# A change to a kernel

A Trainium2 kernel in raw Bass. Each change is traced through the code before it is run; then its result is given, and at the end why.

## The inputs

From the reference program:

~~~python
kernel_name = 'mk_adj_resnorm_d1_adj_r2_e34f85'
_drawn_inputs = setup_inputs
def setup_inputs(seed: int=0):
    np.random.seed(seed)
    _w = jnp.asarray
    def _rec_inputs():
        import jax
        import jax.numpy as jnp
        _gk = jax.random.key(seed)
        x = 7.22e-05 + 1 * jax.random.normal(jax.random.fold_in(_gk, 1), (8, 1024, 256), jnp.float32)
        _a = jax.random.bernoulli(jax.random.fold_in(_gk, 2), 0.00390625, (1024, 1024))
        _a = jnp.logical_or(_a, jnp.swapaxes(_a, -1, -2))
        _a = jnp.logical_or(_a, jnp.eye(1024, dtype=bool))
        _af = _a.astype(jnp.float32)
        _af = _af * jax.random.uniform(jax.random.fold_in(_gk, 3), (1024, 1024), jnp.float32, 0.05, 0.00390622)
        adj = _af
        return (x, adj)
    x, adj = _rec_inputs()
    def _L0_gnn_setup():
        import jax, jax.numpy as jnp
        import numpy as np
        B, N, D, T = (64, 128, 256, 3)
        def _lin(v, W, b):
            return jnp.einsum('...i,oi->...o', v, W) + b
        key = jax.random.key(seed)
        ks = jax.random.split(key, 12)
        s2 = 1.0 / np.sqrt(2 * D)
        s1 = 1.0 / np.sqrt(D)
        return {'x': jax.random.normal(ks[0], (B, N, D), jnp.float32), 'in_mat': jax.random.uniform(ks[1], (N, N), jnp.float32) / N, 'out_mat': jax.random.uniform(ks[2], (N, N), jnp.float32) / N, 'w3_w': jax.random.normal(ks[3], (D, 2 * D), jnp.float32) * s2, 'w3_b': jnp.zeros((D,), jnp.float32), 'u3_w': jax.random.normal(ks[4], (D, D), jnp.float32) * s1, 'u3_b': jnp.zeros((D,), jnp.float32), 'w4_w': jax.random.normal(ks[5], (D, 2 * D), jnp.float32) * s2, 'w4_b': jnp.zeros((D,), jnp.float32), 'w5_w': jax.random.normal(ks[6], (D, 2 * D), jnp.float32) * s2, 'w5_b': jnp.zeros((D,), jnp.float32), 'u5_w': jax.random.normal(ks[7], (D, D), jnp.float32) * s1, 'u5_b': jnp.zeros((D,), jnp.float32)}
    _L0_gnn_all = _L0_gnn_setup()
    _L0_gnn_in = {k: v for k, v in _L0_gnn_all.items() if k in ('w3_w', 'w3_b', 'u3_w', 'u3_b', 'w4_w', 'w4_b', 'w5_w', 'w5_b', 'u5_w', 'u5_b')}
    del _L0_gnn_all
    return {'x': x, 'adj': adj, 'L0_gnn_w3_w': _L0_gnn_in['w3_w'], 'L0_gnn_w3_b': _L0_gnn_in['w3_b'], 'L0_gnn_u3_w': _L0_gnn_in['u3_w'], 'L0_gnn_u3_b': _L0_gnn_in['u3_b'], 'L0_gnn_w4_w': _L0_gnn_in['w4_w'], 'L0_gnn_w4_b': _L0_gnn_in['w4_b'], 'L0_gnn_w5_w': _L0_gnn_in['w5_w'], 'L0_gnn_w5_b': _L0_gnn_in['w5_b'], 'L0_gnn_u5_w': _L0_gnn_in['u5_w'], 'L0_gnn_u5_b': _L0_gnn_in['u5_b']}
def setup_inputs(seed=0):
    import zlib
    import numpy as np
    out = dict(_drawn_inputs(seed))
    spreads = {'L0_gnn_w3_b': (0.0, 0.46),
     'L0_gnn_u3_b': (0.0, 0.407),
     'L0_gnn_w4_b': (0.0, 0.8),
     'L0_gnn_w5_b': (0.0, 0.1),
     'L0_gnn_u5_b': (0.0, 0.1)}
    factors = {'L0_gnn_w3_w': 2.983, 'L0_gnn_w4_w': 7.184}
    for name, (base, spread) in spreads.items():
        noise = np.random.default_rng([zlib.crc32(name.encode()), seed]).standard_normal(out[name].shape)
        drawn = base * np.exp(spread * noise) if base else spread * noise
        out[name] = jnp.asarray(drawn.astype(out[name].dtype))
    for name, factor in factors.items():
        out[name] = (out[name] * factor).astype(out[name].dtype)
    return out
~~~

## The kernel

This version passes the check below. Parts that the changes do not touch are left out, as marked.

~~~python
from contextlib import ExitStack
import concourse.bass as bass
from concourse import mybir
F32 = mybir.dt.float32
F32R = mybir.dt.float32r
ALU = mybir.AluOpType
ACT = mybir.ActivationFunctionType
P = 128
STEPS = 3
EPS = 1e-5
DMA = 16
EXCHANGE = 16 * DMA
FIRST, HOME = 16512, 17920
STREAM, S3, A12, S4 = (0, 0), (0, 1), (1, 0), (1, 1)
TILE = {"B11": 0, "T4": 0, "B21": 1, "T3": 1, "T2": 2, "T1": 3, "B22": 4}
MOVING = ((2, 3), (1, 4))
SPLIT = ("w4", "w5")
# ... lines 18 to 20 left out
def gnn_program(nc, x, adj, w3_w, w3_b, u3_w, u3_b, w4_w, w4_b, w5_w, w5_b, u5_w, u5_b, out):
    B, N, D = x.shape
    Q, SQ = 4, 32
    KT = N // P
    DT = D // P
    CH = 512
    CHUNKS = N // CH
    TAIL = CH // P
    KC = KT // 2
# ... lines 30 to 32 left out
    with ExitStack() as ctx:
# ... lines 34 to 54 left out
        with nc.sbuf_tensor("adj_whole", [P, 2, 2, KC, CHUNKS, CH], F32) as adj_whole:
            pass
        adj_ops = sb("adj_ops", [P, 2, 2, KC, CHUNKS, CH], F32R)
        with nc.sbuf_tensor("adjT", [P, KT, CHUNKS, CH], F32) as adjT:
# ... lines 59 to 64 left out
        with nc.sbuf_tensor("weight_rows", [P, 4, 2 * CH], F32) as weight_rows:
# ... lines 66 to 69 left out
        h_nodes = sb("h_nodes", [P, Q, DT, KT, SQ])
        with nc.sbuf_tensor("weight_sums", [P, KT, D], F32R) as weight_sums_in:
# ... lines 72 to 76 left out
        saved_S4 = nc.dram_tensor("saved_S4", [P, 2, KC, CH], F32, kind="Internal").ap()
        saved_sums = nc.dram_tensor("saved_sums", [P, KT * D], F32, kind="Internal").ap()
# ... lines 79 to 83 left out
        held_1, held_2, held_5 = (held[:, i, :] for i in range(3))
        def sums_of(t, w, low):
            i = 2 * SPLIT.index(w) + low
            return t.rearrange("p k d -> p (k d)")[:, i * 4 * P:(i + 1) * 4 * P]
        def first_sums(w, low):
            return sums_of(h_nodes[:].rearrange("p i a k d -> p i (a k d)"), w, low)
        def halves_of(t):
            return [t.rearrange("p a b -> p (a b)")[:, i * N:(i + 1) * N] for i in range(2)]
        adj_row = halves_of(rbuf[:]) + halves_of(h_nodes[:].rearrange("p i a k d -> p i (a k d)"))
        adj_row += halves_of(x_res[:]) + halves_of(hT[1][:].rearrange("p r a n -> p r (a n)"))
        w_row = {w: weight_rows[:, i, :].rearrange("p (a i) -> p a i", a=DT) for i, w in enumerate(("w3", "w4", "w5"))}
# ... lines 95 to 105 left out
        s_S4 = sem("S4_saved_or_loaded")
        s_sums = sem("weight_sums_ready")
        s_sums_hi = sem("weight_sums_hi_ready")
        s_sums_lo = sem("weight_sums_lo_ready")
        s_sums_saved = sem("weight_sums_saved")
        s_sums_in = sem("weight_sums_loaded")
# ... lines 112 to 114 left out
        s_w_whole = sem("weights_kept_whole")
# ... lines 116 to 136 left out
        s_S_lo = sem("adj_sums_lo_ready")
# ... lines 138 to 141 left out
        s_w_lo = sem("weights_lo_ready")
# ... lines 143 to 171 left out
        s_op_lo = {m: sem(f"{m}_lo_ready") for m in TILE}
        s_T = {m: sem(f"{m}_whole") for m in ("T1", "T2", "T4", "T3")}
# ... lines 174 to 209 left out
        def exchanged(a):
            return h_nodes[:, :, a, :, :].rearrange("p i k d -> p k i d")
# ... lines 212 to 226 left out
        def whole_home(q):
            return adj_ops[:, q[0], :, :, q[1], :].bitcast(F32)
        def D_part(m, low):
            return home(S4, low)[:, m - 1, :]
        def D_whole(m):
            return adj_whole[:, S4[0], 1, m - 1, S4[1], :]
        def kept_V(low):
            return adj_whole[:, S4[0], low, 0, S4[1], :]
# ... lines 235 to 253 left out
        def last_h(c, a):
            i = 2 * c + a
            return h_nodes[:].rearrange("p i a k d -> p (i a k d)")[:, i * CH:(i + 1) * CH]
# ... lines 257 to 264 left out
        def turns(eng, turn):
            turn(0, 0, first=True)
# ... lines 267 to 272 left out
        def kind(pos, first, last):
            return (pos == 0 and not first) or pos == POS - 1, pos in (0, POS - 1), not (last and pos == POS - 1)
        block = ctx.enter_context(nc.Block())
        @block.sync
        def _(sp):
            def nat(t, n):
                rows = t[n:n + 1, :, :] if isinstance(n, int) else t[bass.ds(n, 1), :, :]
                return rows.rearrange("b (k p) d -> p (b k) d", p=P)
            def load_adj(j):
                sp.dma_start(adj_row[j], adj[j * P:(j + 1) * P, :]).then_inc(s_adj[j], DMA)
            def load_x_in(n):
                sp.dma_start(x_in[:], nat(x, n)).then_inc(s_xin, DMA)
            def load_x_res(n):
                sp.dma_start(x_res[:], nat(x, n)).then_inc(s_xres, DMA)
            def exchange_to_nodes(done, n, moved):
                for c in range(CHUNKS):
                    sp.wait_ge(done, nth(n, c))
                    for r in (2 * c, 2 * c + 1):
                        for i in range(Q):
                            sp.dma_start(h_nodes[r * SQ:(r + 1) * SQ, i, :, :, :].rearrange("p a k d -> p (a k d)"),
                                         rbuf[i * SQ:(i + 1) * SQ, r, :]).then_inc(moved, DMA)
            def exchange_to_features(i_h, blocks, n):
                for half_ in range(2):
                    sp.wait_ge(s_blocks, nth(n, half_))
                    for i in (2 * half_, 2 * half_ + 1):
                        for r in range(Q):
                            sp.dma_start(hT[i_h][i * SQ:(i + 1) * SQ, r, :, :].rearrange("p a n -> p (a n)"),
                                         blocks[r * SQ:(r + 1) * SQ, i, :]).then_inc(s_prep, DMA)
            for j in range(KC):
                load_adj(j)
            x_0 = nat(x, 0)
            sp.dma_start(x_in[:, 0:KC, :], x_0[:, 0:KC, :]).then_inc(s_x_half, DMA)
            sp.dma_start(x_in[:, KC:KT, :], x_0[:, KC:KT, :]).then_inc(s_xin, DMA)
            for j in range(KC, KT):
                load_adj(j)
            for w, src in (("w3", w3_w), ("w4", w4_w), ("w5", w5_w), ("u3", u3_w), ("u5", u5_w)):
                sp.dma_start(w_row[w], src.rearrange("(a p) i -> p a i", p=P)).then_inc(s_w, DMA)
            exchange_to_features(0, rbuf, 0)
            sp.wait_ge(s_nat_lo, 2)
            load_x_in(1)
# ... lines 313 to 320 stand in the diff
                final, fresh, prepare = kind(pos, first, last)
                n = 2 * p - 1 if pos == 0 else 2 * p
                if not first:
# ... lines 324 to 329 stand in the diff
                if final:
                    exchange_to_nodes(s_fblocks, n, s_fin)
                if fresh and prepare:
                    exchange_to_features(1 - i, x_res[:].rearrange("p (i k) d -> p i (k d)", i=Q), g + 1)
                elif not fresh:
                    exchange_to_nodes(s_blocks, g + 1, s_prep)
                if final and prepare:
                    sp.wait_ge(s_prep, EXCHANGE * (g + 2))
                    load_x_res(n)
# ... lines 339 to 352 stand in the diff
                    sp.dma_start(whole_home(S4), saved_S4).then_inc(s_S4, DMA)
                if pos == POS - 2 and not last:
                    load_x_in(2 * p + 2)
                if pos == POS - 2 and last:
                    for c in range(CHUNKS):
                        for h in range(2):
                            sp.dma_start(last_tiles(c, h), last_rows(x, c, h)).then_inc(s_xin, DMA)
                if pos == POS - 1 and not last:
                    sp.wait_ge(s_op_lo["B22"], g + 1)
                    load_x_in(2 * p + 3)
            turns(sp, turn)
            for c in range(CHUNKS):
                sp.wait_ge(s_out, B)
                if c == 1:
                    sp.wait_ge(s_end_out, 1)
                for h in range(2 - c):
                    sp.dma_start(last_rows(out, c, h), last_tiles(c, h)).then_inc(s_end_stored, DMA)
            sp.wait_ge(s_end_stored, DMA * 2 * CHUNKS)
            sp.wait_ge(s_stored, DMA * (B - 1))
        @block.gpsimd
        def _(pool):
            nc.gpsimd.memset(ident[:], 0.0).then_inc(s_ident0, 1)
            nc.gpsimd.memset(minus_half[:], -0.5).then_inc(s_half, 1)
            pool.wait_ge(s_ident0, 1)
            nc.gpsimd.affine_select(out=ident[:], in_=ident[:], compare_op=ALU.not_equal, fill=1.0, base=0,
                                    pattern=[[-1, P]], channel_multiplier=1).then_inc(s_ident, 1)
            for i, b in enumerate((w3_b, u3_b, w4_b, w5_b, u5_b)):
                pool.dma_start(bias_row[i * DT:(i + 1) * DT, :], b.rearrange("(a p) -> a p", p=P)).then_inc(s_b, DMA)
            nc.gpsimd.memset(large_home[:], 0.0).then_inc(s_res_free, 1)
            pool.wait_ge(s_half, 1)
            def rows(m, ks):
                pool.wait_ge(s_var, m + 1)
                nc.gpsimd.tensor_tensor(rstd[:, ks], var_eps[:, ks], minus_half[:, ks], ALU.pow).then_inc(s_rstd, 1)
                pool.wait_ge(s_mean, m + 1)
                pool.wait_ge(s_rstd, m + 1)
                nc.gpsimd.tensor_tensor(shift[:, ks], minus_mean[:, ks], rstd[:, ks], ALU.mult).then_inc(s_shift, 1)
            def normalise_and_store(n):
                rows(n, slice(0, KT))
# ... lines 391 to 408 left out
        def _(pe):
            def product(ps, stationary, moving_, opens=True, closes=True, continues=False, outs=range(DT)):
                for a in outs:
                    todo = [(s, m) for k, (m_hi, m_lo) in enumerate(moving_)
                            for s, m in ((stationary(0, k, a), m_hi), (stationary(1, k, a), m_hi),
                                         (stationary(0, k, a), m_lo))]
                    for n, (s, m) in enumerate(todo):
# ... lines 416 to 418 left out
            def block_product(ps, m, hi, lo, adds=False):
                node = tiles[:, TILE[m]]
                for k in range(KC):
                    cols = slice(k * P, (k + 1) * P)
                    for n, (low, mov) in enumerate(((0, hi), (1, hi), (0, lo))):
# ... lines 424 to 426 left out
            def quarter(ps, w, m, moving_, opens=True):
                block = {1: (1, 0), 2: (0, 0), 4: (0, 1)}
                total = {5: 0, 6: 1, 7: 2, 3: 3}
                def stationary(low):
# ... lines 431 to 433 left out
                    return sums_of(weight_sums_in[:], w, low)[:, total[m] * P:(total[m] + 1) * P]
                for n, (low, mov) in enumerate(((0, 0), (1, 0), (0, 1))):
# ... lines 436 to 442 left out
            def S_block(ps, c, a, opens):
                for k in range(DT):
                    for n, (w_, low) in enumerate(((w_hi, 0), (w_lo, 0), (w_hi, 1))):
# ... lines 446 to 455 left out
            def half_A(c, h, ks=range(KT)):
                def cols(t):
                    return t.rearrange("p (r h n) -> p h r n", r=2, h=2)[:, h]
                for k in ks:
                    K, kt = divmod(k, KC)
                    for a in range(DT):
                        node = tiles[:, 2 * K + a, :, kt * P:(kt + 1) * P]
                        mov = adj_ops[:, K, :, kt, c, :]
                        for n, (s, m) in enumerate(((0, 0), (1, 0), (0, 1))):
# ... lines 465 to 480 left out
            def weight_turn(s, ws):
                for i, w in enumerate(ws):
# ... lines 483 to 521 left out
            def turn(p, pos, first=False, last=False):
                g = POS * p + pos
                prepare = kind(pos, first, last)[2]
                def block_products():
                    pe.wait_ge(s_cand, nth4(g - 1, 0, 0))
                    pe.wait_ge(s_A11, DMA * g)
                    pe.wait_ge(s_op_lo["B11"], g)
                    block_product(X, "B11", home(STREAM, 0), home(STREAM, 1)).then_inc(s_P[1], 1)
                    pe.wait_ge(s_cand, nth4(g - 1, 0, 1))
                    pe.wait_ge(s_op_lo["B21"], g)
                    block_product(Z, "B21", home(A12, 0), home(A12, 1)).then_inc(s_P[2], 1)
                    pe.wait_ge(s_S_lo, 4)
                    pe.wait_ge(s_held1, g)
                    pe.wait_ge(s_op_lo["T2"], g)
                    block_product(X, "T2", S2_hi, S2_lo, adds=True).then_inc(s_P[6], 1)
                    pe.wait_ge(s_cand, nth4(g - 1, 1, 0))
                    pe.wait_ge(s_op_lo["T1"], g)
                    block_product(Y, "T1", S1_hi, S1_lo).then_inc(s_P[5], 1)
                    pe.wait_ge(s_held2, g)
                    pe.wait_ge(s_op_lo["T3"], g)
                    block_product(X, "T3", home(S3, 0), home(S3, 1), adds=True).then_inc(s_P[7], 1)
                    pe.wait_ge(s_held5, g)
                    pe.wait_ge(s_op_lo["B22"], g)
                    pe.wait_ge(s_S4, DMA * (1 + 4 * p + max(pos - 1, 0)))
                    block_product(Y, "B22", home(S4, 0), home(S4, 1), adds=True).then_inc(s_P[3], 1)
                    pe.wait_ge(s_C22, g)
                    pe.wait_ge(s_A22, DMA * (g + 1))
                    pe.wait_ge(s_op_lo["T4"], g)
# ... lines 550 to 572 left out
                def V_from_h(c):
                    ps = slot[c]
                    for k in range(DT):
                        pe.wait_ge(s_rh_lo, nth4(g, c, k))
                        for a in range(DT):
                            for n, (s, low) in enumerate(((w_hi, 0), (w_lo, 0), (w_hi, 1))):
# ... lines 579 to 587 left out
                def split_weights():
# ... lines 589 to 594 left out
                    pe.wait_ge(s_sums_in, DMA * (p + 1))
# ... lines 596 to 637 left out
                if first:
# ... lines 639 to 669 left out
            for p in range(PAIRS):
                for pos in range(POS):
                    turn(p, pos, first=p == pos == 0, last=p == PAIRS - 1 and pos > 0)
        @block.scalar
        def _(act):
            def copy(dst, src):
                return nc.scalar.activation(dst, src, ACT.Copy)
            def normalise(m, t, rows):
                act.wait_ge(s_shift, m + 1)
                for k in rows:
                    row = nc.scalar.activation(t[:, k, :], t[:, k, :], ACT.Identity, scale=rstd[:, k:k + 1],
                                               bias=shift[:, k:k + 1])
                row.then_inc(s_out, 1)
            def adj_hi(j):
                for h in range(2):
                    act.wait_ge(s_adjT, 2 * j + h + 1)
                    copy(first_columns(0, j, h), turned(j, h)).then_inc(s_adj_hi, 1)
            def adj_whole(j):
                for h in range(2):
                    act.wait_ge(s_adj_lo, 2 * j + h + 1)
                    copy(whole_columns(j, h), turned(j, h)).then_inc(s_adj_f, 1)
            def first_nodes_hi(K, loaded):
                act.wait_ge(loaded, DMA)
                copy(tiles[:, 2 * K:2 * K + 2, 0, :].rearrange("p a (k f) -> p k a f", k=KC),
                     x_in[:, K * KC:(K + 1) * KC, :].rearrange("p k (a f) -> p k a f", a=DT)).then_inc(s_nat_hi, 1)
            def weight_hi(s, n, ws):
                act.wait_ge(s_wT, n)
                for k, w in enumerate(ws):
                    last = copy(w_hi[w][:].rearrange("p a o -> p (a o)"), slot[s][:, k, :])
                last.then_inc(s_w_hi, 1)
            for j in range(KC):
                adj_hi(j)
            first_nodes_hi(0, s_x_half)
            first_nodes_hi(1, s_xin)
            adj_whole(2)
            adj_whole(3)
            adj_whole(1)
            for j in range(KC, KT):
                adj_hi(j)
                if j % 2:
                    adj_whole(j - 1)
                    adj_whole(j)
            weight_hi(2, 1, ("u3", "w4"))
# ... lines 713 to 721 stand in the diff
                g = POS * p + pos
                i = pos % 2
                final, fresh, prepare = kind(pos, first, last)
                n = 2 * p - 1 if pos == 0 else 2 * p
                def C_hi(c, a, src):
                    copy(agg[:, c, 0, a, :], src).then_inc(s_C_hi[c][a], 1)
                def h_hi(c):
                    copy(like_h(moving(c, 0)), chunk(i, c)).then_inc(s_h_hi, 1)
                def r(c):
                    act.wait_ge(s_R, nth(g, c))
                    if first:
                        act.wait_ge(s_prep, EXCHANGE)
                    elif final:
                        act.wait_ge(s_fin, EXCHANGE * (n + 1))
                    else:
                        act.wait_ge(s_prep, EXCHANGE * (g + 2))
                    for a in range(DT):
                        gate = nc.scalar.activation(gates(c)[:, a, :], slot[2 + c][:, a, :], ACT.Sigmoid,
                                                    bias=bias[:, 1, a:a + 1])
                    gate.then_inc(s_r, 1)
                def z(c):
                    act.wait_ge(s_Z, nth(g, c))
                    for a in range(DT):
                        gate = nc.scalar.activation(slot[2 + c][:, a, :], slot[2 + c][:, a, :], ACT.Sigmoid,
                                                    bias=bias[:, 0, a:a + 1])
                    gate.then_inc(s_z, 1)
                def rh_hi(c):
                    act.wait_ge(s_rh, nth(g, c))
                    if prepare:
                        act.wait_ge(s_Va, nth(g, c))
                    else:
                        act.wait_ge(s_S, nth(g - 1, c))
                    for k in range(DT):
                        copy(rh_part(c, 0, not prepare)[:, k, :], gates(c)[:, k, :]).then_inc(s_rh_hi, 1)
                def candidate(c, a):
                    return nc.scalar.activation(gates(c)[:, a, :], slot[c][:, a, :], ACT.Tanh, bias=bias[:, 2, a:a + 1])
                def last_candidate(c):
# ... lines 759 to 763 left out
                def tile_of_S_free(c):
                    if first:
# ... lines 766 to 768 left out
                def B11_hi():
                    if first:
# ... lines 771 to 777 left out
                    copy(operand("B11", 0), natural(0, 0, fresh)).then_inc(s_op_hi["B11"], 1)
                def T1_T2_hi():
                    tile_of_S_free(0)
                    act.wait_ge(s_T["T1"], g + 1)
                    copy(tiles[:, TILE["T1"], 0, :], held_1).then_inc(s_op_hi["T1"], 1)
                    act.wait_ge(s_T["T2"], g + 1)
                    copy(tiles[:, TILE["T2"], 0, :], held_2).then_inc(s_op_hi["T2"], 1)
                def B21_B22_hi():
                    tile_of_S_free(1)
                    copy(operand("B21", 0), natural(1, 0, fresh)).then_inc(s_op_hi["B21"], 1)
                    copy(operand("B22", 0), natural(1, 1, fresh)).then_inc(s_op_hi["B22"], 1)
                def first_half():
                    for c in range(CHUNKS):
# ... lines 791 to 793 left out
                        if c == 0:
                            weight_hi(2, 3, ("u5",))
                            copy(bias_in[:].rearrange("p b a -> p (b a)"), slot[2][:, 1, 0:5 * DT]
# ... lines 797 to 802 left out
                    copy(home(S3, 0), S3_f).then_inc(s_S_hi, 1)
                    act.wait_ge(s_bias, 3)
                def S4_S1_hi():
                    act.wait_ge(s_A22, DMA)
                    act.wait_ge(s_S_f, 4)
                    copy(home(S4, 0), S4_f).then_inc(s_S_hi, 1)
                    act.wait_ge(s_S_lo, 1)
                    copy(S1_hi, S1_f).then_inc(s_S_hi, 1)
                def S2_hi_():
                    act.wait_ge(s_S_lo, 2)
                    copy(S2_hi, S2_f).then_inc(s_S_hi, 1)
                def half():
                    act.wait_ge(s_P[1], g)
                    act.wait_ge(s_op_lo["T1"], g)
                    act.wait_ge(s_T["T2"], g)
                    copy(held_1, X).then_inc(s_held1, 1)
                    act.wait_ge(s_T["T4"], g)
                    copy(tiles[:, TILE["T4"], 0, :], held_5).then_inc(s_op_hi["T4"], 1)
                    act.wait_ge(s_P[2], g)
                    act.wait_ge(s_T["T3"], g)
                    copy(tiles[:, TILE["T3"], 0, :], held_2).then_inc(s_op_hi["T3"], 1)
                    act.wait_ge(s_P[6], g)
                    act.wait_ge(s_op_lo["T3"], g)
                    copy(held_2, X).then_inc(s_held2, 1)
# ... lines 827 to 834 left out
                    act.wait_ge(s_op_lo["T4"], g)
                    copy(held_5, Y).then_inc(s_held5, 1)
# ... lines 837 to 849 left out
                def D_hi(m):
                    copy(D_part(m, 0), D_whole(m)).then_inc(s_D_hi, 1)
                def split_hi():
# ... lines 853 to 859 left out
                    copy(RZ, RX).then_inc(s_kept, 1)
# ... lines 861 to 863 left out
                    copy(RW, RY).then_inc(s_kept, 1)
# ... lines 865 to 869 left out
                    copy(VZ, VX).then_inc(s_kept, 1)
                def split_gates():
# ... lines 872 to 878 left out
                    copy(kept_R6, RX).then_inc(s_kept, 1)
                    act.wait_ge(s_split, nth_split(k, "V5"))
                    copy(VW, VY).then_inc(s_kept, 1)
# ... lines 882 to 884 left out
                    copy(kept_R7, RX).then_inc(s_kept, 1)
                    act.wait_ge(s_split, nth_split(k, "V6"))
                    copy(kept_V(0), VX).then_inc(s_kept, 1)
# ... lines 888 to 893 left out
                    copy(kept_V(1), VX).then_inc(s_kept, 1)
                    T1_T2_hi()
                    act.wait_ge(s_Z, nth(g, 0))
                    rh_hi(0)
                    z(0)
                    B21_B22_hi()
                    act.wait_ge(s_Z, nth(g, 1))
                    rh_hi(1)
                    z(1)
                    for c in range(CHUNKS):
                        act.wait_ge(s_V, nth(g, c))
                        for a in range(DT):
                            candidate(c, a).then_inc(s_cand, 1)
                if first:
                    first_half()
                else:
                    half()
                if splits(pos):
                    split_gates()
                    return
                if prepare and not first:
                    B11_hi()
                    T1_T2_hi()
                r(0)
                if first:
                    S4_S1_hi()
                    r(1)
                    S2_hi_()
                    z(0)
                    rh_hi(0)
                    B11_hi()
                    B21_B22_hi()
                    T1_T2_hi()
                elif prepare:
                    B21_B22_hi()
                    r(1)
                    z(0)
                    rh_hi(0)
# ... lines 932 to 937 stand in the diff
                            candidate(c, a).then_inc(s_cand, 1)
                else:
                    rh_hi(0)
                    r(1)
                    rh_hi(1)
                    z(0)
                    last_candidate(0)
                    z(1)
                    last_candidate(1)
            turns(act, turn)
            normalise(B - 1, x_in, range(TAIL))
            act.wait_ge(s_end_out, 1)
            act.dma_start(last_rows(out, 1, 1), last_tiles(1, 1)).then_inc(s_end_stored, DMA)
        @block.vector
        def _(dve):
            def lo(dst, src, hi):
                return nc.vector.tensor_tensor(dst, src, hi.bitcast(F32), ALU.subtract)
            def add(dst, one, other):
                return nc.vector.tensor_tensor(dst, one, other, ALU.add)
            def sub(dst, one, other):
                return nc.vector.tensor_tensor(dst, one, other, ALU.subtract)
            def adj_lo(j):
                for h in range(2):
                    dve.wait_ge(s_adj_hi, 2 * j + h + 1)
                    lo(first_columns(1, j, h), turned(j, h), first_columns(0, j, h)).then_inc(s_adj_lo, 1)
            def by_blocks(t):
                return t.rearrange("p (b d) -> p b d", d=SQ)
            def blocks_of_x(half_, blocks):
                x_v = x_in[:].rearrange("p k (a i d) -> p i a k d", a=DT, i=Q)
                out_v = blocks.rearrange("p i (a k q) -> p i a k q", a=DT, k=KT)
                for i in (2 * half_, 2 * half_ + 1):
                    t = nc.vector.transpose(out_v[:, i], x_v[:, i])
                t.then_inc(s_blocks, 1)
            def blocks_of_h(i, c, g, done):
                dve.wait_ge(s_h, nth(g, c))
                nc.vector.transpose(by_blocks(gates(c).rearrange("p r n -> p (r n)")),
                                    by_blocks(hT[i][:, 2 * c:2 * c + 2, :, :].rearrange("p r a n -> p (r a n)"))
                                    ).then_inc(done, 1)
            def first_nodes_lo(K):
                dve.wait_ge(s_nat_hi, K + 1)
                at = [tiles[:, 2 * K:2 * K + 2, low, :].rearrange("p a (k f) -> p k a f", k=KC) for low in range(2)]
                lo(at[1], x_in[:, K * KC:(K + 1) * KC, :].rearrange("p k (a f) -> p k a f", a=DT), at[0]
                   ).then_inc(s_nat_lo, 1)
            def row0_whole():
                for h in range(2):
                    add(whole_columns(0, h), first_columns(0, 0, h).bitcast(F32), first_columns(1, 0, h).bitcast(F32)
                        ).then_inc(s_row0_f, 1)
            for j in range(KC):
                adj_lo(j)
            first_nodes_lo(0)
            first_nodes_lo(1)
            blocks_of_x(0, rbuf[:])
            blocks_of_x(1, rbuf[:])
            for j in range(KC, KT):
                adj_lo(j)
                if j == KC + 1:
                    row0_whole()
            dve.wait_ge(s_w, 5 * DMA)
            for w in ("w3", "w4", "w5"):
                add(w_row[w][:, :, 0:D], w_row[w][:, :, 0:D], w_row[w][:, :, D:2 * D]).then_inc(s_wsum, 1)
            dve.wait_ge(s_wsum, 3)
            sub(w_row["dz"][:, :, 0:D], w_row["w3"][:, :, 0:D], w_row["w4"][:, :, 0:D]).then_inc(s_wdiff, 1)
            def weight_sums(k, whole):
                dve.wait_ge(s_w_whole, k + 1)
                A11, A12, A21, A22 = (whole[:, it, ot * P:(ot + 1) * P] for ot in range(DT) for it in (1, 0))
                S1_w, S2_w, S3_w, S4_w = (first_sums(SPLIT[k], 1)[:, i * P:(i + 1) * P] for i in range(4))
                add(S1_w, A21, A22).then_inc(s_sums, 1)
                sub(S3_w, A11, A21).then_inc(s_sums, 1)
                dve.wait_ge(s_sums, 4 * k + 2)
                sub(S2_w, S1_w, A11).then_inc(s_sums, 1)
                dve.wait_ge(s_sums, 4 * k + 3)
                sub(S4_w, A12, S2_w).then_inc(s_sums, 1)
            def weight_sums_lo(k):
                dve.wait_ge(s_sums_hi, k + 1)
                low = first_sums(SPLIT[k], 1)
# ... lines 1013 to 1020 stand in the diff
                last.then_inc(s_w_lo, 1)
            dve.wait_ge(s_adj_f, 2 * (KT - 1))
            dve.wait_ge(s_row0_f, 2)
            add(S1_f, A21_f, A22_f).then_inc(s_S_f, 1)
            weight_lo(2, 1, ("u3", "w4"))
# ... lines 1026 to 1033 stand in the diff
                sub(cand, cand, h).then_inc(s_diff, 1)
                dve.wait_ge(s_z, nth(g, c))
                dve.wait_ge(s_diff, nth(g, c))
                nc.vector.tensor_tensor(gates(c), gates(c), slot[2 + c][:], ALU.mult).then_inc(s_step, 1)
                dve.wait_ge(s_step, nth(g, c))
                add(h, h, cand).then_inc(s_h, 1)
            def last_kept():
                h = chunk(1, 1)
                dve.wait_ge(s_z, nth(POS * PAIRS - 1, 1))
                dve.wait_ge(s_rh_lo, nth4(POS * PAIRS - 1, 1, 1))
                nc.vector.tensor_tensor(like_h(gates(1)), like_h(slot[3][:]), h, ALU.mult).then_inc(s_end_zh, 1)
                dve.wait_ge(s_end_zh, 1)
                sub(h, h, like_h(gates(1))).then_inc(s_end_kept, 1)
            def update_last(c):
                i = 1
                for a in range(DT):
                    h = hT[i][:, 2 * c:2 * c + 2, a, :].rearrange("p r (k q) -> p r k q", k=KT)
                    cand = gates(c)[:, a, :]
                    dve.wait_ge(s_end_cand, nth(c, a))
                    if c == 0:
                        sub(cand, cand, hT[i][:, 2 * c:2 * c + 2, a, :]).then_inc(s_end_diff, 1)
                        dve.wait_ge(s_z, nth(POS * PAIRS - 1, c))
                        dve.wait_ge(s_end_diff, nth(c, a))
                    nc.vector.tensor_tensor(cand, cand, slot[2 + c][:, a, :], ALU.mult).then_inc(s_end_step, 1)
                    dve.wait_ge(s_end_step, nth(c, a))
                    add(last_h(c, a).rearrange("p (k r q) -> p r k q", k=KT, r=2), h,
                        cand.rearrange("p (r k q) -> p r k q", k=KT, r=2)).then_inc(s_end_h, 1)
            def last_residual(c):
                ps = slot[2 - 2 * c]
                for h in range(2):
                    rows = x_in[:, c * TAIL + 2 * h:c * TAIL + 2 * h + 2, :].rearrange("p k d -> p (k d)")
                    dve.wait_ge(s_end_T, nth(c, h))
                    add(rows, rows, ps[:, h, :]).then_inc(s_res, 1)
                dve.wait_ge(s_res, DT * (B - 1) + nth(c, 1))
            def residual(n):
                dve.wait_ge(s_xres, DMA * (n + 1))
                dve.wait_ge(s_fin, EXCHANGE * (n + 1))
                for a in range(DT):
# ... lines 1072 to 1090 left out
            def turn(p, pos, first=False, last=False):
                g = POS * p + pos
                i = pos % 2
                final, fresh, prepare = kind(pos, first, last)
# ... lines 1095 to 1100 left out
                    lo(like_h(moving(c, 1)), chunk(i, c), like_h(moving(c, 0))).then_inc(s_h_lo, 1)
                def late_lo(m, whole):
                    dve.wait_ge(s_op_hi[m], g)
                    lo(tiles[:, TILE[m], 1, :], whole, tiles[:, TILE[m], 0, :]).then_inc(s_op_lo[m], 1)
                def blocks_of_next_x():
                    dve.wait_ge(s_xin, DMA * (2 * p + (2 if pos == 0 else 3)))
                    if not first:
                        dve.wait_ge(s_res_free, n + 1)
                    blocks = x_res[:].rearrange("p (i k) d -> p i (k d)", i=Q)
                    blocks_of_x(0, blocks)
                    blocks_of_x(1, blocks)
                def first_half():
                    C_lo(0, 0, slot[0][:, 0, :])
                    C_lo(0, 1, slot[0][:, 1, :])
                    weight_lo(2, 3, ("u5",))
                    dve.wait_ge(s_bias_in, 1)
                    for k, (a, b) in enumerate(((0, 1), (2, 1), (3, 4))):
                        add(bias[:, k, :], bias_in[:, a, :], bias_in[:, b, :]).then_inc(s_bias, 1)
                    dve.wait_ge(s_S_f, 2)
                    sub(S2_f, S1_f, A11_f).then_inc(s_S_f, 1)
                    dve.wait_ge(s_S_f, 3)
                    sub(S4_f, A12_f, S2_f).then_inc(s_S_f, 1)
                    h_lo(0)
                    C_lo(1, 0, slot[1][:, 0, :])
                    C_lo(1, 1, slot[1][:, 1, :])
                    h_lo(1)
                    dve.wait_ge(s_S_hi, 1)
                    lo(home(S3, 1), S3_f, home(S3, 0)).then_inc(s_S_lo, 1)
                def S4_lo():
                    dve.wait_ge(s_S_hi, 2)
                    lo(home(S4, 1), S4_f, home(S4, 0)).then_inc(s_S_lo, 1)
                def S1_lo_():
                    dve.wait_ge(s_S_hi, 3)
                    lo(S1_lo, S1_f, S1_hi).then_inc(s_S_lo, 1)
                def S2_lo_():
                    dve.wait_ge(s_S_hi, 4)
                    lo(S2_lo, S2_f, S2_hi).then_inc(s_S_lo, 1)
                def half():
# ... lines 1139 to 1146 stand in the diff
                    late_lo("T4", held_5)
                    C_lo(0, 0, Z)
                    dve.wait_ge(s_P[5], g)
                    h_lo(0)
                    dve.wait_ge(s_P[7], g)
                    dve.wait_ge(s_held5, g)
                    add(held_5, X, held_5).then_inc(s_C22, 1)
                    if fresh and prepare:
                        blocks_of_next_x()
                    if splits(pos):
                        C_lo(1, 1, held_5)
                    dve.wait_ge(s_P[3], g)
                    dve.wait_ge(s_held2, g)
                    add(Y, held_2, Y).then_inc(s_C12, 1)
                    if splits(pos):
                        return
                    h_lo(1)
                    C_lo(1, 1, held_5)
                    C_lo(0, 1, Y)
                    C_lo(1, 0, X)
                def sums_of_nodes():
                    if fresh:
                        dve.wait_ge(s_xin, DMA * (2 * p + (2 if pos == 0 else 3)))
                    else:
                        dve.wait_ge(s_prep, EXCHANGE * (g + 2))
                    sub(by_feature(held_1), natural(0, 1, fresh), natural(0, 0, fresh)).then_inc(s_T["T1"], 1)
                    dve.wait_ge(s_T["T1"], g + 1)
                    sub(by_feature(held_2), natural(1, 1, fresh), by_feature(held_1)).then_inc(s_T["T2"], 1)
                    dve.wait_ge(s_T["T2"], g + 1)
                    sub(by_feature(held_5), natural(1, 0, fresh), by_feature(held_2)).then_inc(s_T["T4"], 1)
                def node_operand_lo(m, whole):
                    dve.wait_ge(s_op_hi[m], g + 1)
                    lo(operand(m, 1), whole, operand(m, 0)).then_inc(s_op_lo[m], 1)
                def early_lo():
                    node_operand_lo("B11", natural(0, 0, fresh))
                    node_operand_lo("T1", by_feature(held_1))
                    node_operand_lo("T2", by_feature(held_2))
                def T3_sum():
                    dve.wait_ge(s_op_lo["T2"], g + 1)
                    sub(by_feature(held_2), natural(1, 1, fresh), natural(0, 1, fresh)).then_inc(s_T["T3"], 1)
                def late_node_lo():
                    T3_sum()
                    node_operand_lo("B21", natural(1, 0, fresh))
                    node_operand_lo("B22", natural(1, 1, fresh))
# ... lines 1191 to 1201 left out
                def split_turn():
# ... lines 1203 to 1209 left out
                    C_lo(1, 0, X)
                    dve.wait_ge(s_D, 4 * k - 2)
                    sub(D_whole(4), X, D_whole(2)).then_inc(s_D, 1)
                    sub(D_whole(3), D_whole(2), held_5).then_inc(s_D, 1)
                    D_lo(2)
                    C_lo(0, 1, Y)
                    dve.wait_ge(s_D, 4 * k)
                    D_lo(3)
                    D_lo(4)
                    sums_of_nodes()
                    node_operand_lo("B11", natural(0, 0, fresh))
                    dve.wait_ge(s_kept, nth_kept(k, "R6"))
                    add(RY, RY, kept_R6).then_inc(s_whole, 1)
                    dve.wait_ge(s_kept, nth_kept(k, "R7"))
                    add(RW, RW, kept_R7).then_inc(s_whole, 1)
                    dve.wait_ge(s_kept, nth_kept(k, "V6"))
                    add(VY, VY, kept_V(0)).then_inc(s_whole, 1)
                    rh(0)
                    dve.wait_ge(s_kept, nth_kept(k, "V7"))
                    add(VW, VW, kept_V(1)).then_inc(s_whole, 1)
                    rh(1)
                    node_operand_lo("T1", by_feature(held_1))
                    node_operand_lo("T2", by_feature(held_2))
                    T3_sum()
                    rh_lo(0)
                    node_operand_lo("B21", natural(1, 0, fresh))
                    node_operand_lo("B22", natural(1, 1, fresh))
                    rh_lo(1)
                    update(g, i, 0)
                if first:
                    first_half()
                    blocks_of_next_x()
                    rh(0)
                    S4_lo()
                    sums_of_nodes()
                    rh(1)
                    S1_lo_()
# ... lines 1247 to 1254 stand in the diff
                    T3_sum()
                    update(g, i, 0)
                    return
                half()
                if splits(pos):
                    split_turn()
                    return
                if prepare:
                    sums_of_nodes()
                    early_lo()
                    rh(0)
                    late_node_lo()
                    rh(1)
                    if pos == POS - 1:
                        residual(n)
                        dve.wait_ge(s_res, nth(n, 1))
                        statistics(x_res, range(KT))
                        variances(n, range(KT), KT * n)
                    if pos == 0:
                        residual(n)
                    rh_lo(0)
                    if pos == 0:
                        dve.wait_ge(s_res, nth(n, 1))
                        statistics(x_res, range(KT))
                    rh_lo(1)
                    if pos == 0:
                        variances(n, range(KT), KT * n)
                    update(g, i, 0)
                else:
                    residual(n)
                    rh(0)
                    dve.wait_ge(s_res, nth(n, 1))
                    rh_lo(0)
                    statistics(x_res, range(KT))
                    rh(1)
                    rh_lo(1)
                    variances(n, range(KT), KT * n)
# ... lines 1292 to 1330 left out
~~~

## The check

Each version is built for the chip and then run in the instruction-level simulator with its race detector on. The run must end, and the outputs must be finite and agree with the reference within bounds. A version can fail by a data race, a semaphore race, a deadlock, NaN or inf, wrong values, a read of memory that it has not written, or a refusal by the build. The simulator fills memory that was never written with NaN and refuses most reads of bytes that still belong to an earlier tile.

## Change 1, to the kernel above

~~~diff
--- before.py
+++ after.py
@@ -313,8 +313,6 @@
             sp.wait_ge(s_adj_lo, 2 * KT)
             sp.dma_start(saved[0], whole_home(STREAM)).then_inc(s_A11, DMA)
             sp.dma_start(saved[1], whole_home(S4)).then_inc(s_A22, DMA)
-            sp.wait_ge(s_sums_lo, len(SPLIT))
-            sp.dma_start(saved_sums, h_nodes[:].rearrange("p i a k d -> p (i a k d)")).then_inc(s_sums_saved, DMA)
             def turn(p, pos, first=False, last=False):
                 g = POS * p + pos
                 i = pos % 2
@@ -324,6 +322,11 @@
                     sp.wait_ge(s_A22, DMA)
                     sp.wait_ge(s_P[1], g)
                     sp.dma_start(whole_home(STREAM), saved[1]).then_inc(s_A22, DMA)
+                if pos == 1:
+                    sp.wait_ge(s_sums_saved, DMA)
+                    sp.wait_ge(s_T["T3"], g)
+                    sp.wait_ge(s_op_lo["B22"], g)
+                    sp.dma_start(weight_sums_in[:].rearrange("p k d -> p (k d)").bitcast(F32), saved_sums).then_inc(s_sums_in, DMA)
                 if not prepare:
                     sp.wait_ge(s_res_free, n + 1)
                     load_x_res(n)
@@ -339,14 +342,11 @@
                 if prepare and not first:
                     sp.wait_ge(s_P[4], g)
                     sp.dma_start(whole_home(STREAM), saved[0]).then_inc(s_A11, DMA)
-                if pos == 0:
-                    if first:
-                        sp.wait_ge(s_S_lo, 2)
-                        sp.dma_start(saved_S4, whole_home(S4)).then_inc(s_S4, DMA)
-                        sp.wait_ge(s_sums_saved, DMA)
-                    sp.wait_ge(s_T["T3"], g + 1)
-                    sp.wait_ge(s_op_lo["B22"], g + 1)
-                    sp.dma_start(weight_sums_in[:].rearrange("p k d -> p (k d)").bitcast(F32), saved_sums).then_inc(s_sums_in, DMA)
+                if first:
+                    sp.wait_ge(s_S_lo, 2)
+                    sp.dma_start(saved_S4, whole_home(S4)).then_inc(s_S4, DMA)
+                    sp.wait_ge(s_sums_lo, len(SPLIT))
+                    sp.dma_start(saved_sums, h_nodes[:].rearrange("p i a k d -> p (i a k d)")).then_inc(s_sums_saved, DMA)
                 if splits(pos):
                     sp.wait_ge(s_Va, nth(g, 1))
                     sp.wait_ge(s_whole, nth_whole(4 * p + pos, "VW"))
@@ -713,9 +713,6 @@
             weight_hi(3, 2, ("dz", "w5"))
             for k, w in enumerate(SPLIT):
                 copy(first_sums(w, 0), slot[2 + k][:, 1, :]).then_inc(s_w_whole, 1)
-            for k, w in enumerate(SPLIT):
-                act.wait_ge(s_sums, 4 * k + 4)
-                copy(first_sums(w, 0).bitcast(F32R), first_sums(w, 1)).then_inc(s_sums_hi, 1)
             act.wait_ge(s_half, 1)
             nc.scalar.activation(sigmoid_of[:], minus_half[:], ACT.Sigmoid)
             def turn(p, pos, first=False, last=False):
@@ -932,6 +929,10 @@
                 if prepare:
                     z(1)
                     rh_hi(1)
+                    if first:
+                        for k, w in enumerate(SPLIT):
+                            act.wait_ge(s_sums, 4 * k + 4)
+                            copy(first_sums(w, 0).bitcast(F32R), first_sums(w, 1)).then_inc(s_sums_hi, 1)
                     for c in range(CHUNKS):
                         act.wait_ge(s_V, nth(g, c))
                         for a in range(DT):
@@ -1013,8 +1014,6 @@
                 lo(low.bitcast(F32R), low, first_sums(SPLIT[k], 0)).then_inc(s_sums_lo, 1)
             def weight_lo(s, n, ws):
                 dve.wait_ge(s_w_hi, n)
-                if n <= len(SPLIT):
-                    weight_sums(n - 1, first_sums(SPLIT[n - 1], 0).rearrange("p (a o) -> p a o", a=DT))
                 for k, w in enumerate(ws):
                     last = lo(w_lo[w][:].rearrange("p a o -> p (a o)"), slot[s][:, k, :],
                               w_hi[w][:].rearrange("p a o -> p (a o)"))
@@ -1026,8 +1025,6 @@
             weight_lo(3, 2, ("dz", "w5"))
             dve.wait_ge(s_S_f, 1)
             sub(S3_f, A11_f, A21_f).then_inc(s_S_f, 1)
-            for k in range(len(SPLIT)):
-                weight_sums_lo(k)
             def update(g, i, c):
                 h, cand = chunk(i, c), like_h(gates(c))
                 dve.wait_ge(s_cand, nth4(g, c, 1))
@@ -1139,8 +1136,11 @@
                     dve.wait_ge(s_prep, EXCHANGE * (g + 1))
                     done = s_fblocks if final else s_blocks
                     blocks_of_h(1 - i, 0, g - 1, done)
+                    if pos == 1:
+                        late_lo("T3", held_2)
                     update(g - 1, 1 - i, 1)
-                    late_lo("T3", held_2)
+                    if pos != 1:
+                        late_lo("T3", held_2)
                     blocks_of_h(1 - i, 1, g - 1, done)
                     dve.wait_ge(s_held1, g)
                     add(Z, Z, held_1).then_inc(s_C11, 1)
@@ -1247,8 +1247,12 @@
                     rh_lo(0)
                     node_operand_lo("B11", natural(0, 0, fresh))
                     node_operand_lo("B21", natural(1, 0, fresh))
+                    for k, w in enumerate(SPLIT):
+                        weight_sums(k, first_sums(w, 0).rearrange("p (a o) -> p a o", a=DT))
                     rh_lo(1)
                     node_operand_lo("T2", by_feature(held_2))
+                    for k in range(len(SPLIT)):
+                        weight_sums_lo(k)
                     S2_lo_()
                     node_operand_lo("T1", by_feature(held_1))
                     node_operand_lo("B22", natural(1, 1, fresh))
~~~

### Trace

1. The hunks in order.
 - SP preface: drops the `s_sums_lo` wait and the `saved_sums` store from `h_nodes`.
 - SP turn: the `weight_sums_in` load moves from the end of pos 0 to pos 1, with its waits written as `g`.
 - SP end of turn 0: the `saved_S4` store stays, and the `saved_sums` store joins it.
 - ACT preface: the `s_sums` waits and the `first_sums(w, 0)` high copies leave. They return in turn 0 after `rh_hi(1)`.
 - DVE `weight_lo`: `weight_sums` leaves, and its `s_w_whole` wait with it. `weight_sums_lo` leaves the preface.
 - DVE `half`: at pos 1, `late_lo("T3")` goes before `update`.
 - DVE turn 0: `weight_sums` before `rh_lo(1)`, `weight_sums_lo` before `S2_lo_`.

2. Does anything overwrite `h_nodes` during its longer life? It holds 4*2*8*32 = 2048 floats per partition, four sums blocks of 512 columns. Turn 0 has `fresh` true and `final` false, so SP runs `exchange_to_features`, which writes `hT[1]`. The first writer of `h_nodes` is `exchange_to_nodes` in turn 1. SP there first runs `sp.wait_ge(s_sums_saved, DMA)`, so the store has landed.

3. Is `saved_sums` complete when stored and loaded? SP waits `s_sums_lo` at 2. Each increment follows `s_sums_hi`, k+1, so all four blocks are written. The load waits for 16 on `s_sums_saved`. In later pairs that wait is already met and the DRAM bytes are unchanged.

4. Are the moved load's thresholds the same? Old: pos 0, `g + 1` = 6p+1 if POS is 6. New: pos 1, `g` = 6p+1. The values agree for any POS. In turn 1 SP first waits `s_P[1]` at g, which the PE raises from turn 0's candidates and operands, with no need of `s_sums_in`. PE `split_weights` still waits `DMA * (p + 1)`. No cycle appears in the printed waits.

5. Can turn 0 deadlock?
 - DVE: `weight_sums(0)` needs `s_w_whole` 1, and `weight_sums(1)` needs 2. Both come from the ACT preface. `s_sums` reaches 8 before `rh_lo(1)`.
 - ACT: `z(1)` and `rh_hi(1)` precede the waits on 4 and 8, so `rh_lo(1)` is served first. `s_sums_hi` then reaches 2 and releases `weight_sums_lo`.
 - `S2_lo_` needs `s_S_hi` 4 from an earlier ACT step. T2's high part was also copied earlier. This chain ends.

6. Does `late_lo("T3")` before `update` at pos 1 form a cycle? It needs ACT's T3 high copy, which needs `s_P[2]` at g. The PE raises that after `s_cand` of turn 0 chunk 0 and `s_op_lo["B21"]`. Neither needs `update(g - 1, 1 - i, 1)`. ACT's `copy(held_2, X)` still waits `s_op_lo["T3"]`, so `held_2` keeps its reader protected.

7. Are the added loops' names harmful? `k` and `w` become locals of `turn`, set only when `first`, and the split functions do not run in that turn. Where `split_gates` and `split_turn` get their `k` is in left-out lines.

8. The removed block in `weight_lo` carried a wait. Old DVE order for n=1: `s_w_hi` 1, then `dve.wait_ge(s_w_whole, k + 1)` = 1, four sums, then `lo` from `slot[2][:, 0, :]` and `slot[2][:, 1, :]`. For n=2 it waited `s_w_whole` 2 before reading `slot[3]`. New order: `s_w_hi` only, then the `lo` reads.

9. What does ACT do meanwhile? `weight_hi(2, 1, ...)`, `weight_hi(3, 2, ...)`, then `copy(first_sums(w, 0), slot[2 + k][:, 1, :])`. So ACT reads `slot[2][:, 1, :]` (w4) and `slot[3][:, 1, :]` (w5) after `s_w_hi` 1 and 2 have been sent. DVE reads the same two regions once those values arrive. ACT waits for no `s_w_lo` there, and DVE no longer waits for `s_w_whole`. The two reads are unordered.

10. Is `slot` PSUM, and does a read against a read matter? The transposes and matmuls land there, and a [P, 512] fp32 part fills one 2 KiB bank. The Trainium skill's PSUM page says that ScalarE and VectorE on one bank and quadrant at once collide, reads against reads included, and that nothing arbitrates. Both accesses span the partitions and the same bank.

11. Can they overlap in time? By the Trainium skill's VectorE page, a 512-element fp32 PSUM read takes about (120 + 512)/0.96 ≈ 660 ns. DVE reads u3 first, then w4 at roughly 660 to 1320 ns after `s_w_hi` 1. ACT makes two copies for slot 3, at (172 + 512)/1.2 ≈ 570 ns each, then reads w4 from about 1140 ns if `s_wT` 2 is already there. For w5, DVE reads at roughly 1980 to 2640 ns and ACT at 1710 to 2280 ns. Overlap is plausible in both banks. Their order rests on timing alone.

12. Does the surrounding code treat such reads as needing order? `adj_whole` waits `s_adj_lo` before ACT re-reads `turned(j, h)`, which DVE has just read. In `first_half`, `C_hi` and `C_lo` signal by `[c][a]`, one bank each. This agrees with keeping engines apart by bank, though the destinations' aliasing is partly unseen.

13. A second consequence: `s_w_lo` used to imply that the whole copy from that slot was done, and no longer does. The u5 transpose and the bias later reuse `slot[2]`; ACT reads `slot[2][:, 1, 0:5 * DT]`. If the PE relied on `s_w_lo` alone before writing there, its write is unordered with ACT's read of w4. The PE's waits are left out, so this remains only a possibility.

14. Weighing: the moved sums, the store, the load and the T3 order all close. The fault met first is in the weight preface, where ACT's whole copy and DVE's `lo` share a PSUM bank with no wait between them. Values would probably stay right without a collision check. The forecast is a PSUM bank conflict. The remaining doubt is whether the detector counts two reads.

Verdict before the run: it fails with a data race (chance of passing: 36 in 100).

### Result

The version failed with a data race.

~~~text
PsumBankConflict: PSUM bank conflict (core 0): DVE READ(slot2) and the earlier Activation READ(slot2) both use PSUM bank 5, partitions 0-31, and nothing orders them: the earlier instruction is Activation instruction #37 and engine DVE is only synchronized with Activation instructions through #34.
Prior Instruction I-6867 : ACT Activation out=[dt.float32@h_nodes_set:[[2048, 128], [1, 512]]] in=[dt.float32@slot2_set+512:[[1024, 128], [1, 512]], 0, 1, 0] func=ActivationFunctionType.Copy  update:S[weights_kept_whole]++1
Current Instruction I-8141 : DVE TensorTensor out=[dt.float32r@w4T_lo_set:[[512, 128], [1, 512]]] in=[dt.float32@slot2_set+512:[[1024, 128], [1, 512]], dt.float32@w4T_hi_set:[[512, 128], [1, 512]]] op=AluOpType.subtract  update:S[weights_lo_ready]++1
~~~

## Trying a fix

Steps 8 to 10 found it. Activation #37 is the `weights_kept_whole` copy of w4, `slot2_set+512`; DVE's `w4T_lo_set` subtraction is synchronized only through #34, which ends `weight_hi(2, 1, ...)`. `weight_lo` needs `s_w_whole` back for bank 5, and for w5.

~~~diff
--- before.py
+++ after.py
@@ -1015,4 +1015,6 @@
             def weight_lo(s, n, ws):
                 dve.wait_ge(s_w_hi, n)
+                if n <= len(SPLIT):
+                    dve.wait_ge(s_w_whole, n)
                 for k, w in enumerate(ws):
                     last = lo(w_lo[w][:].rearrange("p a o -> p (a o)"), slot[s][:, k, :],
~~~

Counts 1 and 2 put both `lo` calls after ACT's whole copies of w4 and w5, as in the passing kernel. ACT raises them without waiting for `s_w_lo`, so no new cycle appears, and `s_w_lo` again implies that those copies are done. The sums stay in turn 0. The remaining risk is a second fault in the moved sums, store or load whose order rests on left-out lines; the printed waits there close. Chance of passing: 84 in 100.

The patched version passed the check.

The run confirms that the restored counts clear the conflict; the patched version was not run on a chip. The patch cures it: DVE's `lo` waits for ACT's whole copy of the same slot, and so for the dz and w5 high copies that ACT makes before it, as in the passing kernel. The forecast's "without waiting for `s_w_lo`" holds for ACT's own lines; the PE's lines there are left out, but a PE wait for `s_w_lo` before `s_wT` 2 would have closed a cycle, and the run ended. The moved sums, store, load and T3 order were run only together.

## Why change 1 failed

The rule is in the message and on the Trainium skill's PSUM page: two engines on one bank and quadrant must be ordered, reads against reads included. Before the change, `weight_sums` held `dve.wait_ge(s_w_whole, k + 1)` ahead of the `lo` reads in the first two calls of `weight_lo`, so the wait for the sums' input also protected the bank. The change took that wait to turn 0 with the sums. The message shows only the w4 reads in bank 5; the same fault for w5 follows from the code.

A chip would be harmed if the reads overlap: the page measures error 1004 and wrong data in colliding readers.

The trace in hindsight. The forecast was right, and by the real cause. Steps 8 and 9 decided it.

The times in step 11 recount correctly, but they are estimates.

The result settles the doubt in step 14: the detector does count two reads. That step's "Values would probably stay right" can be said of the simulator only; on a chip, reads that collide mostly return wrong data. Step 12 leaned on the unprinted body of `C_lo`. Step 13, a PE write into `slot[2]` after `s_w_lo` alone, rested on left-out PE waits and stays unshown; in the patched version `s_w_lo` again implies that the whole copies are done, so that route is closed there. The passing result agrees with the closings of steps 2 to 7.

To carry over. When a block of work is moved to another place in an engine's program, list the waits inside it and ask which later accesses relied on them. Two engines that only read one PSUM bank and quadrant still need an order.
